# A change to a kernel

A Trainium2 kernel in raw Bass. Each change is traced through the code before it is run; then its result is given, and at the end why.

## The inputs

The reference program's inputs, by name, type and shape:

~~~text
x: float32 [1, 256, 256]
ctx_768: float32 [1, 4096, 192]
mask_1x1xSxS2_bk0: bool [1, 1, 256, 4096]
L0_xattn_ln_gamma: float32 [256]
L0_xattn_ln_beta: float32 [256]
L0_xattn_Wq: float32 [256, 1024]
L0_xattn_Wkv: float32 [192, 2048]
L0_xattn_Wo: float32 [1024, 256]
L0_xattn_bo: float32 [256]
L0_attn_Wqkv_w: float32 [768, 256]
L0_attn_Wqkv_b: float32 [768]
L0_attn_proj: float32 [24, 16]
L0_attn_out_w: float32 [256, 256]
L0_attn_out_b: float32 [256]
L0_ffn_w_q: float32 [2048, 256]
L0_ffn_keys: float32 [8, 64, 2, 128]
L0_ffn_expert_down: float32 [4096, 256]
L0_ffn_expert_up: float32 [4096, 256]
L0_ffn_norm_w: float32 [256]
L1_xattn_Wq: float32 [256, 256]
L1_xattn_bq: float32 [256]
L1_xattn_Wk: float32 [192, 256]
L1_xattn_bk: float32 [256]
L1_xattn_Wv: float32 [192, 256]
L1_xattn_bv: float32 [256]
L1_attn_wq: float32 [256, 256]
L1_attn_bq: float32 [256]
L1_attn_wk: float32 [256, 256]
L1_attn_bk: float32 [256]
L1_attn_wv: float32 [256, 256]
L1_attn_bv: float32 [256]
L1_attn_wo: float32 [256, 256]
L1_attn_bo: float32 [256]
L1_ffn_W_gate_router: float32 [256, 8]
L1_ffn_expert_bias: float32 [8]
L1_ffn_Wg: float32 [8, 256, 192]
L1_ffn_Wu: float32 [8, 256, 192]
L1_ffn_Wd: float32 [8, 192, 256]
L1_ffn_Wg_s: float32 [256, 192]
L1_ffn_Wu_s: float32 [256, 192]
L1_ffn_Wd_s: float32 [192, 256]
~~~

## The kernel

This version passes the check below. Parts that the changes do not touch are left out, as marked.

~~~python
from contextlib import ExitStack
import numpy as np
import concourse.bass as bass
from concourse import mybir
STAGES = 6
ACT = mybir.ActivationFunctionType
ALU = mybir.AluOpType
AX = mybir.AxisListType
F32 = mybir.dt.float32
F32R = mybir.dt.float32r
BF16 = mybir.dt.bfloat16
U32 = mybir.dt.uint32
I32 = mybir.dt.int32
U8 = mybir.dt.uint8
P = 128
T = 256
TT = T // P
D = 256
DC = D // P
# ... lines 20 to 22 left out
NBLK = S2 // BLK
# ... lines 24 to 26 left out
LH, LM = 16, 24
EXPERTS = 4096
ET = EXPERTS // P
EH, NK = 8, 64
GS = 16
# ... lines 32 to 37 stand in the diff
ROWS = ["L0_xattn_bo", "L0_attn_v_b", "L0_attn_out_b", "L1_attn_bv", "L1_attn_bo"]
class Chain:
    def __init__(self, eng, sem):
        self.eng, self.sem, self.n = eng, sem, 0
    def __call__(self, ins):
        self.n += 1
        ins.then_inc(self.sem, 1)
        self.eng.wait_ge(self.sem, self.n)
def build(nc, a, out):
    with ExitStack() as ctx:
        def sb(name, shape, dt=F32):
            return ctx.enter_context(nc.sbuf_tensor(name, shape, dt))
        def at_end(name, shape, back):
            return nc.alloc_sbuf_tensor_at(name, shape, F32R, offset=nc.sbuf_base - 4 * back)
        def sem(name):
            return ctx.enter_context(nc.semaphore(name))
        bank = [ctx.enter_context(nc.psum_tensor(f"bank{i}", [P, 512], F32)) for i in range(8)]
        ident = sb("ident", [P, P])
        turns = sb("turns", [P, XH])
        ones = sb("ones", [P, P])
# ... lines 58 to 70 left out
            return columns[:, k:k + 1]
        def row(name):
            k = ROWS.index(name) * D
# ... lines 74 to 81 stand in the diff
            return keys_in_u[:, (h - 8) * BLK:(h - 7) * BLK] if h < XH - 1 else keys_in_qT[:, :]
        v_blk = region_a[:, 4096:8192].rearrange("p (t n) -> p t n", t=KT_PER)
        wkv = region_a[:, 8192:12288].rearrange("p (c n) -> p c n", c=2)
        wq = region_a[:, 12288:14336].rearrange("p (c n) -> p c n", c=2)
        o_acc = region_g[:, 0:2048].rearrange("p (t n) -> p t n", t=TT)
        prob = region_g[:, 2048:4096].rearrange("p (b t k) -> p b t k", b=2, t=TT)
        probT = region_g[:, 4096:6144].rearrange("p (b t k) -> p b t k", b=2, t=TT)
        mask_w = region_g[:, 6144:8192]
        oT = region_g[:, 2048:4096].rearrange("p (c n) -> p c n", c=8)
        wo = sb("wo", [P, 8, D])
        qT = sb("qT", [P, 8, T])
        keys_in_qT = at_end("keys_in_qT", [P, BLK], 8 * T)
        qT_flat = qT[:, :, :].rearrange("p m q -> p (m q)")
        region_u = sb("region_u", [P, 8192])
        keys_in_u = at_end("keys_in_u", [P, 7 * BLK], 8192 - 4224)
        region_d = sb("region_d", [P, 8192])
# ... lines 98 to 107 left out
        def part(region, at, size):
            return region[:, at:at + size]
# ... lines 110 to 113 left out
        fq = part(region_a, 4096, 1024).rearrange("p (t h m) -> p t h m", t=TT, h=LH)
        fk = part(region_a, 5120, 1024).rearrange("p (t h m) -> p t h m", t=TT, h=LH)
        fqT = part(region_a, 6144, 1024).rearrange("p (c n) -> p c n", c=4)
        fkT = part(region_a, 7168, 1024).rearrange("p (c n) -> p c n", c=4)
        mixed0 = part(region_a, 8192, 4096).rearrange("p (h i) -> p h i", h=LH)
        mixed1 = part(region_a, 12288, 2048).rearrange("p (h i) -> p h i", h=LH)
        s2 = part(region_g, 0, 1024).rearrange("p (b t k) -> p b t k", b=2, t=TT)
        p2 = part(region_g, 1024, 1024).rearrange("p (b t k) -> p b t k", b=2, t=TT)
        p2T = part(region_g, 2048, 1024).rearrange("p (b k) -> p b k", b=2)
        v2 = part(region_g, 3072, TT * LH * 32).rearrange("p (t h d) -> p t h d", t=TT, h=LH)
        lin = part(region_g, 4672, TT * D).rearrange("p (t h d) -> p t h d", t=TT, h=LH)
# ... lines 125 to 138 stand in the diff
        hidden = region_g[:, :].rearrange("p (h t) -> p h t", h=ET)
        hot_lo = part(region_a, 0, GS * P).bitcast(BF16).rearrange("p (b l s) -> p b l s", b=2, s=GS)
        hot_hi = part(region_a, 2048, 3 * GS * ET).bitcast(BF16).rearrange("p (b w h s) -> p b w h s", b=2, w=3, s=GS)
# ... lines 142 to 147 left out
        top = part(region_a, 5632, TT * 2 * EH * 8).rearrange("p (t g k) -> p t g k", t=TT, g=2 * EH)
        top_i = part(region_a, 5888, TT * 2 * EH * 8).bitcast(U32).rearrange("p (t g k) -> p t g k", t=TT, g=2 * EH)
        top_f = part(region_a, 6144, TT * 2 * EH * 8).rearrange("p (t g k) -> p t g k", t=TT, g=2 * EH)
# ... lines 151 to 184 left out
        w5 = wo[:, :, :].rearrange("p c n -> p (c n)").rearrange("p (w c n) -> p w c n", w=4, c=DC)
        q5T = part(region_g, 0, 512).rearrange("p (c n) -> p c n", c=DC)
        k5T = part(region_g, 512, 512).rearrange("p (c n) -> p c n", c=DC)
        v5 = part(region_g, 1024, 512).rearrange("p (t n) -> p t n", t=TT)
        s5 = part(region_g, 1536, 512).rearrange("p (t n) -> p t n", t=TT)
        p5 = part(region_g, 2048, 512).rearrange("p (t n) -> p t n", t=TT)
        p5T = part(region_g, 2560, 512)
        keep5 = part(region_g, 6016, 512).rearrange("p (t n) -> p t n", t=TT)
        fill5 = part(region_g, 6528, 512).rearrange("p (t n) -> p t n", t=TT)
# ... lines 194 to 206 stand in the diff
        qk_bias = sb("qk_bias", [P, 8])
        q_ls = sb("q_ls", [P, TT, LH])
        k_ls = sb("k_ls", [P, TT, LH])
        k_max = sb("k_max", [P, LH])
        k_stab = sb("k_stab", [P, LH])
        nm2 = sb("nm2", [P, TT, LH])
        sum2 = sb("sum2", [P, TT, LH])
        stat = sb("stat", [P, 4, TT, LH])
        ctx_a = sb("ctx_a", [P, BLK])
        ctx_b = sb("ctx_b", [P, BLK])
        ctx_b_rest = at_end("ctx_b_rest", [P, BLK], BLK)
# ... lines 218 to 232 left out
        x_in, weights_in, mask_in, small_in, wkv_in, wo_in = (
            sem(n) for n in ("x_in", "weights_in", "mask_in", "small_in", "wkv_in", "wo_in"))
        ctx_landed, ctx_free = sem("ctx_landed"), sem("ctx_free")
        dve_step, act_step = sem("dve_step"), sem("act_step")
        consts_set = sem("consts_set")
        blocks_seen, blocks_counted, range_set = sem("blocks_seen"), sem("blocks_counted"), sem("range_set")
        xn_ready, xnT_psum, xnT_ready = sem("xn_ready"), sem("xnT_psum"), sem("xnT_ready")
        q_psum, q_ready = sem("q_psum"), sem("q_ready")
        wkv_upper_set, wkv_split, ctx_split, q_split, q_twice, k_upper_set, k_split, ctx_upper_set = (
            sem(n) for n in ("wkv_upper_set", "wkv_split", "ctx_split", "q_split", "q_twice", "k_upper_set", "k_split",
                             "ctx_upper_set"))
        bias_ready, k_psum, v_psum, v_ready = (
            sem(n) for n in ("bias_ready", "k_psum", "v_psum", "v_ready"))
        s_ready, nm_blk_ready, nm_ready, diff_ready, prob_ready, alpha_ready = (
            sem(n) for n in ("s_ready", "nm_blk_ready", "nm_ready", "diff_ready", "prob_ready", "alpha_ready"))
        pT_psum, pT_ready0, pT_ready1, o_psum, o_added = (
            sem(n) for n in ("pT_psum", "pT_ready0", "pT_ready1", "o_psum", "o_added"))
        l_scaled, run_kept = sem("l_scaled"), sem("run_kept")
        o_normed, oT_psum, oT_ready, y_psum, x_ready = (
            sem(n) for n in ("o_normed", "oT_psum", "oT_ready", "y_psum", "x_ready"))
        var_ready, rstd_ready = sem("var_ready"), sem("rstd_ready")
        stored = sem("stored")
        late_w_in, ctxT_in, ctx_rows_in, masks5_in, moe_in, moe_small_in = (
            sem(n) for n in ("late_w_in", "ctxT_in", "ctx_rows_in", "masks5_in", "moe_in", "moe_small_in"))
        q4_psum, q4_ready, qk4_psum, qk4_ready = (
            sem(n) for n in ("q4_psum", "q4_ready", "qk4_psum", "qk4_ready"))
        s4_psum, nm4_ready, diff4_ready, p4_ready, alpha4_ready, p4T_psum, p4T_ready0, p4T_ready1, o4_psum, o4_added = (
            sem(n) for n in ("s4_psum", "nm4_ready", "diff4_ready", "p4_ready", "alpha4_ready", "p4T_psum",
                             "p4T_ready0", "p4T_ready1", "o4_psum", "o4_added"))
        v5_ready = sem("v5_ready")
        o4_normed, o4T_psum, o4T_ready, ones4_set = (
            sem(n) for n in ("o4_normed", "o4T_psum", "o4T_ready", "ones4_set"))
# ... lines 265 to 270 stand in the diff
        up_in = sem("up_in")
        sim_in, experts_in, wsim_psum, wsim_ready, iota_in = (
            sem(n) for n in ("sim_in", "experts_in", "wsim_psum", "wsim_ready", "iota_in"))
        sim_psum, down_psum, gelu_ready, chosen_ready, chosenT_psum = (
            sem(n) for n in ("sim_psum", "down_psum", "gelu_ready", "chosen_ready", "chosenT_psum"))
        hit_ready, hot_ready, mixw_psum, hidden_ready = (
            sem(n) for n in ("hit_ready", "hot_ready", "mixw_psum", "hidden_ready"))
        lin_in, norm_done = sem("lin_in"), sem("norm_done")
        qk2_psum, q2_ready, k2_ready, v2_psum, v2_ready = (
            sem(n) for n in ("qk2_psum", "q2_ready", "k2_ready", "v2_psum", "v2_ready"))
        fq_psum, fk_psum, k_maxed, k_stab_ready, fq_arg, fk_arg, fq_ready, fk_ready = (
            sem(n) for n in ("fq_psum", "fk_psum", "k_maxed", "k_stab_ready", "fq_arg", "fk_arg", "fq_ready", "fk_ready"))
        k2_diag_zero, k2_diag_in, fq_diag_zero, fq_diag_in, pvT_ready, hvT_ready, turned_psum = (
            sem(n) for n in ("k2_diag_zero", "k2_diag_in", "fq_diag_zero", "fq_diag_in", "pvT_ready", "hvT_ready",
                             "turned_psum"))
        s2_psum, s2_ready, p2_ready, p2T_psum, p2T_ready, pv2_psum = (
            sem(n) for n in ("s2_psum", "s2_ready", "p2_ready", "p2T_psum", "p2T_ready", "pv2_psum"))
        fT_psum, fqT_ready, fkT_ready, mix_psum, mix_ready, hv_psum = (
            sem(n) for n in ("fT_psum", "fqT_ready", "fkT_ready", "mix_psum", "mix_ready", "hv_psum"))
        gap_ready, gap_exp, att_ready, attT_psum, attT_ready = (
            sem(n) for n in ("gap_ready", "gap_exp", "att_ready", "attT_psum", "attT_ready"))
# ... lines 292 to 302 left out
        def layer_norm(dve, step, src, dst, after=None, meanwhile=None):
# ... lines 304 to 309 left out
            nc.vector.tensor_scalar(var[:, :], mv[:, :, 1], EPS_OF_NORM[norms[0]], None, ALU.add).then_inc(var_ready, 1)
# ... lines 311 to 347 left out
        def _(sp):
# ... lines 349 to 351 left out
            sp.dma_start(ident[:, :], a["ident"]).then_inc(small_in, 16)
# ... lines 353 to 361 left out
            first = sp.value_load(rng_i[0:1, 0:1], min_val=0, max_val=NBLK - 1)
# ... lines 363 to 368 left out
            with sp.Fori(0, n_blocks) as i:
                sp.wait_ge(ctx_free, i + 1)
                load_block(within(sp, first + i))
            sp.dma_start(wo[:, :, :], a["Wo"].rearrange("(c p) n -> p c n", p=P)).then_inc(wo_in, 16)
            for dst, name in ((wqk2, "wqk2"), (wv2, "wv2"), (wo2, "wo2")):
                sp.dma_start(dst, a[name].rearrange("(c p) n -> p c n", p=P)).then_inc(lin_in, 16)
            for dst, name in ((proj, "proj"), (minus_half, "minus_half"), (mixT, "mixT"), (qk_bias[:, :], "qk_bias")):
# ... lines 376 to 406 stand in the diff
                sp.dma_start(wq4, a["wq4"].rearrange("(c p) n -> p c n", p=P)).then_inc(late_w_in, 16)
                sp.dma_start(wk4T, a["wk4T"].rearrange("(c p) n -> p c n", p=P)).then_inc(late_w_in, 16)
                sp.dma_start(wv4a, a["wv4"][0:P]).then_inc(late_w_in, 16)
# ... lines 410 to 414 left out
            if STAGES >= 5:
                for w, name in enumerate(("wq5", "wk5", "wv5", "wo5")):
                    sp.dma_start(w5[:, w], a[name].rearrange("(c p) n -> p c n", p=P)).then_inc(late_w_in, 16)
                sp.wait_ge(x_ready, 3)
                sp.dma_start(keep5, a["keep5"].rearrange("p (t n) -> p t n", t=TT)).then_inc(masks5_in, 16)
                sp.dma_start(fill5, a["fill5"].rearrange("p (t n) -> p t n", t=TT)).then_inc(masks5_in, 16)
            if STAGES >= 6:
                sp.dma_start(wr6, a["wr6"].rearrange("(c p) n -> p c n", p=P)).then_inc(moe_small_in, 16)
                sp.dma_start(ebias6, a["ebias6"].partition_broadcast(P)).then_inc(moe_small_in, 16)
                sp.dma_start(iota6, a["iota"][:, 0:MOE]).then_inc(moe_small_in, 16)
                sp.dma_start(owner6, a["owner6"]).then_inc(moe_small_in, 16)
# ... lines 426 to 429 left out
                sp.dma_start(wd6[0:FALL - full * P, full], a["wd6"][full * P:FALL]).then_inc(moe_in, 16)
            sp.wait_ge(x_ready, STAGES)
# ... lines 432 to 434 left out
        def _(pe):
# ... lines 436 to 521 left out
            for c in range(8):
                for t in range(TT):
                    mm = nc.tensor.transpose(bank[c // 2][:, (c % 2) * T + t * P:(c % 2) * T + (t + 1) * P],
                                             o_acc[:, t, c * P:(c + 1) * P], ident[:, :])
# ... lines 526 to 529 left out
            for t in range(TT):
                dst = bank[4][:, t * D:(t + 1) * D]
                nc.tensor.matmul(dst, lhsT=ones[0:1, :], rhs=row("L0_xattn_bo"), start=True, stop=False)
                for c in range(8):
                    mm = nc.tensor.matmul(dst, lhsT=oT[:, c, t * P:(t + 1) * P], rhs=wo[:, c, :],
                                          start=False, stop=c == 7)
# ... lines 536 to 544 stand in the diff
                                          lhsT=wqk2[:, c, m * P:(m + 1) * P], rhs=xnT[:, c, :],
                                          start=c == 0, stop=c == DC - 1)
                if m % 2:
                    mm.then_inc(qk2_psum, 1)
            for t in range(TT):
                dst = bank[6][:, t * D:(t + 1) * D]
                nc.tensor.matmul(dst, lhsT=ones[0:1, :], rhs=row("L0_attn_v_b"), start=True, stop=False)
# ... lines 552 to 555 left out
            for x2, sq, ready, psum, first in ((q2T, q2sq, q2_ready, fq_psum, 0), (k2T, k2sq, k2_ready, fk_psum, 2)):
                pe.wait_ge(ready, 5)
# ... lines 558 to 566 left out
            def scores2(h):
                if h >= 2:
                    pe.wait_ge(s2_ready, h - 1)
# ... lines 570 to 572 left out
                mm.then_inc(s2_psum, 1)
            def turn2(h):
# ... lines 575 to 577 left out
                for j in range(TT):
                    for t in range(TT):
                        mm = nc.tensor.transpose(bank[6 + h % 2][:, (2 * j + t) * P:(2 * j + t + 1) * P],
                                                 p2[:, h % 2, t, j * P:(j + 1) * P], ident[:, :])
                mm.then_inc(p2T_psum, 1)
            def head_rows(banks, h):
                return banks[h // 8][32 * (h % 4):32 * (h % 4) + 32, (h // 4 % 2) * T:(h // 4 % 2 + 1) * T]
            def values2(h):
                pe.wait_ge(p2T_ready, h + 1)
                for j in range(TT):
# ... lines 588 to 593 stand in the diff
                if h < LH:
                    scores2(h)
                if 1 <= h <= LH:
# ... lines 597 to 615 stand in the diff
                    pe.wait_ge(mix_ready, 3 * (c - 1))
                for k in range(2):
                    nc.tensor.matmul(bank[own[k]][:, :], lhsT=fkT[:, c, 0:P],
                                     rhs=fq_diag[:, c, 2 * k:2 * k + 2, :].rearrange("p g n -> p (g n)"),
                                     start=True, stop=True).then_inc(mix_psum, 1)
                nc.tensor.matmul(bank[own[2]][:, :], lhsT=fkT[:, c, P:T], rhs=fq_diag[:, c, :, P:T],
                                 start=True, stop=True).then_inc(mix_psum, 1)
# ... lines 623 to 629 left out
            def turn_back(src, first):
                for t in range(TT):
                    for c in range(4):
                        mm = nc.tensor.transpose(bank[first + t][:, c * P:(c + 1) * P], src[:, c, t * P:(t + 1) * P],
                                                 ident[:, :])
# ... lines 635 to 640 stand in the diff
            products(3)
            mixed_values(2)
            turn_back(pvT, 6)
            mixed_values(3)
            pe.wait_ge(hvT_ready, 2)
            turn_back(hvT, 0)
# ... lines 647 to 663 stand in the diff
                        mm = nc.tensor.matmul(bank[2 + 2 * t + half][:, :], lhsT=xnT[:, c, t * P:(t + 1) * P],
                                              rhs=w_sim[:, c, half * 512:(half + 1) * 512],
                                              start=c == 0, stop=c == DC - 1)
                    mm.then_inc(sim_psum, 1)
            pe.wait_ge(experts_in, 32)
            for e in range(ET):
# ... lines 670 to 672 left out
                for c in range(DC):
                    mm = nc.tensor.matmul(bank[(6, 7, 0, 1)[b % 4]][:, (e % 2) * T:(e % 2 + 1) * T],
                                          lhsT=downT[:, c, e * P:(e + 1) * P], rhs=xnT[:, c, :],
# ... lines 676 to 817 left out
            pe.wait_ge(moe_small_in, 64)
# ... lines 819 to 826 left out
            def gate_and_up(m):
# ... lines 828 to 836 left out
                        mm.then_inc(psum, 1)
                if m == 0:
                    pe.wait_ge(w6_ready, 1)
# ... lines 840 to 847 stand in the diff
                n = rows_of(m)
                pe.wait_ge(h6_ready, m + 1)
                for t in range(TT):
                    mm = nc.tensor.matmul(bank[(7, 0)[t]][:, 0:D], lhsT=h6[0:n, m, t * P:(t + 1) * P],
                                          rhs=wd6[0:n, m, :], start=m == 0, stop=m == FT - 1)
                if m == FT - 1:
                    mm.then_inc(y_psum, 1)
            for m in range(FT + 1):
                if m < FT:
# ... lines 857 to 860 left out
        def _(act):
# ... lines 862 to 867 left out
            for j in range(4):
                two = slice(2 * j, 2 * j + 2)
                act.wait_ge(q_psum, j + 1)
                nc.scalar.activation(qT[:, two, :], bank[2 + j][:, :].rearrange("p (m q) -> p m q", m=2),
                                     ACT.Copy, scale=XD ** -0.5).then_inc(q_ready, 1)
# ... lines 873 to 875 left out
                for s in range(2):
                    own, other = slice(64 * s, 64 * s + 64), slice(64 * (1 - s), 64 * (1 - s) + 64)
                    nc.scalar.copy(q_upper[other, two, s, :], qT[own, two, :]).then_inc(q_twice, 1)
            act.wait_ge(range_set, 1)
            n_blocks = act.value_load(rng_i[0:1, 1:2], min_val=1, max_val=NBLK)
            with act.Fori(0, n_blocks) as i:
                base = act.snap(i * XH)
                base8 = act.snap(i * 8)
                for j in range(8):
# ... lines 885 to 888 left out
                    nc.scalar.copy(keys_of(2 * j + 1)[64:128], bank[2 * (j % 2)][64:128, :]).then_inc(k_upper_set, 1)
# ... lines 890 to 902 left out
                def copy_pT(h):
# ... lines 904 to 906 left out
                    nc.scalar.copy(probT[:, h % 2, 1, :], bank[5][:, :]).then_inc(pT_ready1, 1)
# ... lines 908 to 912 left out
            for j in range(0, 4, 2):
                act.wait_ge(oT_psum, j + 1)
                nc.scalar.copy(oT[:, 2 * j:2 * j + 2, :],
                               bank[j][:, :].rearrange("p (m q) -> p m q", m=2)).then_inc(oT_ready, 1)
# ... lines 917 to 922 stand in the diff
                act.wait_ge(qk2_psum, 3 + m // 2)
                ins = nc.scalar.activation(k2T[:, m, :], bank[4 + m // 2][:, (m % 2) * T:(m % 2 + 1) * T], ACT.Identity,
# ... lines 925 to 934 stand in the diff
                    act.wait_ge(p2T_psum, h - 1)
                for t in range(TT):
                    nc.scalar.activation(p2[:, h % 2, t, :], s2[:, h % 2, t, :], ACT.Exp, scale=-1.0,
                                         bias=nm2[:, t, h:h + 1], accum_out=sum2[:, t, h:h + 1]).then_inc(p2_ready, 1)
            def copy_p2T(h):
# ... lines 940 to 942 left out
                nc.scalar.copy(p2T[:, h % 2, :], bank[6 + h % 2][:, :]).then_inc(p2T_ready, 1)
            def two_chunks(b):
                return bank[b][:, :].rearrange("p (c n) -> p c n", c=2)
            for h in range(LH + 1):
                if h < LH:
# ... lines 948 to 962 stand in the diff
                act.wait_ge(hv_psum, 2 * k + 2)
                nc.scalar.copy(hvT[:, 2 * k:2 * k + 2, :], two_chunks((3, 5)[k])).then_inc(hvT_ready, 1)
            act.wait_ge(attT_psum, 1)
            nc.scalar.copy(attT[:, 0, :], bank[0][:, 0:T]).then_inc(attT_ready, 1)
            if STAGES < 3:
# ... lines 968 to 977 stand in the diff
            for b in range(ET // 2):
                act.wait_ge(down_psum, b + 1)
# ... lines 980 to 982 left out
            if STAGES < 4:
# ... lines 984 to 986 left out
            nc.scalar.copy(xnT[:, 0, :], bank[0][:, 0:T]).then_inc(xnT_ready, 1)
            act.wait_ge(qk4_psum, 1)
            nc.scalar.copy(qk_a, bank[3][:, 0:T]).then_inc(qk4_ready, 1)
# ... lines 990 to 1000 left out
            def copy_p4T(u):
# ... lines 1002 to 1004 left out
                nc.scalar.copy(p4T[:, u % 2, 0:512], bank[4][:, :]).then_inc(p4T_ready0, 1)
# ... lines 1006 to 1011 left out
            nc.scalar.copy(o4T_a, bank[0][:, 0:T]).then_inc(o4T_ready, 1)
# ... lines 1013 to 1016 left out
            nc.scalar.copy(xnT[:, 0, :], bank[0][:, 0:T]).then_inc(xnT_ready, 1)
            act.wait_ge(qkv5_psum, 2)
            for m in range(DC):
                nc.scalar.activation(k5T[:, m, :], bank[4][:, m * T:(m + 1) * T], ACT.Identity,
                                     bias=column("L1_attn_bk", m)).then_inc(qkv5_ready, 1)
# ... lines 1022 to 1026 left out
            nc.scalar.copy(attT[:, 0, :], bank[2][:, 0:T]).then_inc(attT_ready, 1)
# ... lines 1028 to 1031 left out
            nc.scalar.copy(xnT[:, 0, :], bank[0][:, 0:T]).then_inc(xnT_ready, 1)
# ... lines 1033 to 1042 left out
        def _(dve):
            step = Chain(dve, dve_step)
            nc.vector.memset(ones[:, :], 1.0).then_inc(consts_set, 1)
# ... lines 1046 to 1078 left out
            nc.vector.tensor_scalar(xnT[:, 1, :], bank[7][:, 0:T], column("L0_xattn_ln_gamma", 1), column("L0_xattn_ln_beta", 1),
                                    ALU.mult, ALU.add).then_inc(xnT_ready, 1)
            dve.wait_ge(wkv_upper_set, 1)
            nc.vector.tensor_copy(wkv_parts[0:64], wkv[0:64, 1, :]).then_inc(wkv_split, 1)
            nc.vector.tensor_tensor(wkv_parts[64:128], wkv[64:128, 1, :], wkv_upper.bitcast(F32),
                                    ALU.subtract).then_inc(wkv_split, 1)
# ... lines 1085 to 1092 left out
            first = dve.value_load(rng_i[0:1, 0:1], min_val=0, max_val=NBLK - 1)
            n_blocks = dve.value_load(rng_i[0:1, 1:2], min_val=1, max_val=NBLK)
            mask_b = mask_w.bitcast(U8).rearrange("p (t k) -> p t k", t=TT)
            with dve.Fori(0, n_blocks) as i:
# ... lines 1097 to 1104 left out
                nc.vector.tensor_scalar(bias_h[:, :, :], mask_b[:, :, bass.ds(at, BLK)], -1.0, -MASKED,
                                        ALU.add, ALU.mult).then_inc(bias_ready, 1)
# ... lines 1107 to 1113 left out
                def maxima(h):
# ... lines 1115 to 1125 left out
                    nc.vector.tensor_tensor(m_diff[:, h, :], nm_new[:, h, :], nm_run[:, h, :],
                                            ALU.subtract).then_inc(diff_ready, 1)
# ... lines 1128 to 1148 left out
                nc.vector.tensor_tensor(l_run[:, :, :], l_run[:, :, :], alpha[:, :, :], ALU.mult).then_inc(l_scaled, 1)
# ... lines 1150 to 1168 left out
            nc.vector.tensor_tensor(x_res[:, :, :], x_res[:, :, :],
                                    bank[4][:, :].rearrange("p (t d) -> p t d", t=TT), ALU.add).then_inc(x_ready, 1)
            dve.wait_ge(x_ready, 1)
# ... lines 1172 to 1181 left out
            for m in range(4):
                dve.wait_ge(qk2_psum, 1 + m // 2)
                nc.vector.tensor_scalar(q2T[:, m, :], bank[2 + m // 2][:, (m % 2) * T:(m % 2 + 1) * T], 0.5,
                                        qk_bias[:, m:m + 1], ALU.mult, ALU.add).then_inc(q2_ready, 1)
            dve.wait_ge(q2_ready, 4)
            nc.vector.tensor_tensor(q2sq, q2T, q2T, ALU.mult).then_inc(q2_ready, 1)
# ... lines 1188 to 1192 left out
            for t in range(TT):
                dve.wait_ge(fq_psum, t + 1)
                step(nc.vector.tensor_reduce(q_ls[:, t, :], features(t), AX.X, ALU.max))
                nc.vector.tensor_tensor(fq[:, t, :, 0:LM], features(t),
                                        q_ls[:, t, :].unsqueeze(2).to_broadcast([P, LH, LM]), ALU.subtract
                                        ).then_inc(fq_arg, 1)
            for t in range(TT):
                dve.wait_ge(fk_psum, t + 1)
# ... lines 1201 to 1204 left out
            for t in range(TT):
                nc.vector.tensor_tensor(fk[:, t, :, 0:LM], features(2 + t),
                                        k_stab[:, :].unsqueeze(2).to_broadcast([P, LH, LM]), ALU.subtract
                                        ).then_inc(fk_arg, 1)
            for h in range(LH):
                dve.wait_ge(s2_psum, h + 1)
                if h >= 2:
                    dve.wait_ge(p2_ready, 2 * h - 2)
                for t in range(TT):
                    ins = nc.vector.tensor_tensor_reduce(s2[:, h % 2, t, :], bank[4 + h % 2][:, t * T:(t + 1) * T],
# ... lines 1215 to 1224 stand in the diff
            ins.then_inc(gap_ready, 1)
            for c in range(4):
                own = (6, 7, 2) if c % 2 == 0 else (0, 1, 4)
                for k in range(2):
                    dve.wait_ge(mix_psum, 3 * c + k + 1)
                    nc.vector.tensor_tensor(mixed0[:, 4 * c + 2 * k:4 * c + 2 * k + 2, :],
                                            bank[own[k]][:, :].rearrange("p (h i) -> p h i", h=2),
                                            mixT[:, 0:T].unsqueeze(1).to_broadcast([P, 2, T]), ALU.mult
                                            ).then_inc(mix_ready, 1)
                dve.wait_ge(mix_psum, 3 * c + 3)
# ... lines 1235 to 1239 left out
            dve.wait_ge(p2_ready, 2 * LH)
# ... lines 1241 to 1264 left out
            nc.vector.tensor_tensor(x_res[:, :, :], x_res[:, :, :],
                                    bank[2][:, :].rearrange("p (t d) -> p t d", t=TT), ALU.add).then_inc(x_ready, 1)
            dve.wait_ge(x_ready, 2)
# ... lines 1268 to 1279 left out
            for t in range(TT):
                nc.vector.tensor_scalar(xn[:, t], xn[:, t], rstd[:, t:t + 1], None, ALU.mult).then_inc(xn_ready, 1)
# ... lines 1282 to 1370 left out
            nc.vector.tensor_tensor(x_res[:, :, :], x_res[:, :, :],
                                    bank[6][:, :].rearrange("p (t d) -> p t d", t=TT), ALU.add).then_inc(x_ready, 1)
            dve.wait_ge(x_ready, 3)
# ... lines 1374 to 1385 left out
            for m in range(DC):
                nc.vector.tensor_scalar(q4T[:, m, :], bank[2][:, m * T:(m + 1) * T], column("L1_xattn_bq", m), None,
                                        ALU.add).then_inc(q4_ready, 1)
# ... lines 1389 to 1409 left out
            def add_values4(u):
# ... lines 1411 to 1413 left out
                nc.vector.scalar_tensor_tensor(o4[:, t, :], o4[:, t, :], alpha4[:, u:u + 1], bank[6 + u % 2][:, 0:CD],
                                               ALU.mult, ALU.add).then_inc(o4_added, 1)
# ... lines 1416 to 1432 left out
            for t in range(TT):
                nc.vector.tensor_scalar(o4[:, t, :], o4[:, t, :], l4[:, t:t + 1], None, ALU.mult).then_inc(o4_normed, 1)
# ... lines 1435 to 1437 left out
            nc.vector.tensor_tensor(x_res[:, :, :], x_res[:, :, :],
                                    bank[2][:, :].rearrange("p (t d) -> p t d", t=TT), ALU.add).then_inc(x_ready, 1)
            dve.wait_ge(x_ready, 4)
# ... lines 1441 to 1446 left out
            for m in range(DC):
                nc.vector.tensor_scalar(q5T[:, m, :], bank[3][:, m * T:(m + 1) * T], column("L1_attn_bq", m),
                                        D ** -0.5, ALU.add, ALU.mult).then_inc(qkv5_ready, 1)
# ... lines 1450 to 1461 left out
            for t in range(TT):
                ins = nc.vector.tensor_scalar(att_flat[:, t], bank[1][:, t * D:(t + 1) * D], l4[:, t:t + 1], None, ALU.mult)
# ... lines 1464 to 1467 left out
            nc.vector.tensor_tensor(x_res[:, :, :], x_res[:, :, :],
                                    bank[4][:, :].rearrange("p (t d) -> p t d", t=TT), ALU.add).then_inc(x_ready, 1)
            dve.wait_ge(x_ready, 5)
            if STAGES < 6:
# ... lines 1472 to 1477 stand in the diff
            dve.wait_ge(router_exp, 1)
            score, biased, best2, chosen1, weight = (r6[:, k, :, 0:MOE] for k in (0, 1, 2, 3, 5))
            step(nc.vector.tensor_scalar(score, score, 1.0, None, ALU.add))
            step(nc.vector.reciprocal(score, score))
            step(nc.vector.tensor_tensor(biased, score, ebias6.unsqueeze(1).to_broadcast([P, TT, MOE]), ALU.add))
# ... lines 1483 to 1492 left out
            for t in range(TT):
                ins = nc.vector.scalar_tensor_tensor(chosen1[:, t], iota6, best2[:, t, 1:2], chosen1[:, t],
                                                     ALU.is_equal, ALU.add)
            step(ins)
            step(nc.vector.tensor_tensor(chosen1, chosen1, score, ALU.mult))
            step(nc.vector.tensor_reduce(r6_s[:, :], chosen1, AX.X, ALU.add))
            step(nc.vector.tensor_scalar(r6_s[:, :], r6_s[:, :], 1e-20, None, ALU.add))
            step(nc.vector.reciprocal(r6_s[:, :], r6_s[:, :]))
            for t in range(TT):
# ... lines 1502 to 1508 stand in the diff
                dve.wait_ge(silu_ready, m + 1)
                step(nc.vector.tensor_tensor(h6[0:n, m, :], bank[5 + m % 2][0:n, 0:T], silu6[0:n, m % 2, :], ALU.mult))
                nc.vector.tensor_tensor(h6[0:n, m, :], bank[5 + m % 2][0:n, T:2 * T], h6[0:n, m, :], ALU.mult
                                        ).then_inc(h6_ready, 1)
            dve.wait_ge(y_psum, 6)
            for t in range(TT):
                ins = nc.vector.tensor_tensor(x_res[:, t], x_res[:, t], bank[(7, 0)[t]][:, 0:D], ALU.add)
            ins.then_inc(x_ready, 1)
        @block.gpsimd
        def _(pool):
            pool.wait_ge(q_split, 8)
            for s in range(2):
                own, other = slice(64 * s, 64 * s + 64), slice(64 * (1 - s), 64 * (1 - s) + 64)
                for half in (own, other):
                    nc.gpsimd.tensor_tensor(q_rest[half, :, s, :], qT[own, :, :], q_upper[own, :, s, :].bitcast(F32),
                                            ALU.subtract).then_inc(q_twice, 1)
            if STAGES < 2:
# ... lines 1526 to 1539 stand in the diff
    f = {k: np.asarray(v) for k, v in i.items()}
    f["L0_attn_v_b"] = f["L0_attn_Wqkv_b"][2 * D:]
    wqk = np.zeros((D, 2 * LH, 32), np.float32)
    wqk[:, :, :16] = f["L0_attn_Wqkv_w"][:2 * D].T.reshape(D, 2 * LH, 16)
    bqk = np.zeros((2 * LH, 32), np.float32)
    bqk[:, :16] = f["L0_attn_Wqkv_b"][:2 * D].reshape(2 * LH, 16)
    proj, minus_half = np.zeros((4, 32, 4, 32), np.float32), np.zeros((4, 32, 4, 32), np.float32)
# ... lines 1547 to 1549 left out
    query, key = np.arange(T)[:, None], np.arange(T)[None, :]
    window = (key <= query) & (key >= query - 128)
    mixT = ((key <= query) - 0.25 * window).T.astype(np.float32)
    a = {
# ... lines 1554 to 1559 left out
        "wqk2": wqk.reshape(D, -1), "wv2": np.ascontiguousarray(f["L0_attn_Wqkv_w"][2 * D:].T),
        "wo2": np.ascontiguousarray(f["L0_attn_out_w"].T), "qk_bias": np.ascontiguousarray(bqk.reshape(8, P).T),
        "proj": proj.reshape(P, P),
        "w_q": f["L0_ffn_w_q"], "keysT": np.ascontiguousarray(f["L0_ffn_keys"].transpose(3, 0, 2, 1).reshape(P, -1)),
        "downT": np.ascontiguousarray(f["L0_ffn_expert_down"].T), "up": f["L0_ffn_expert_up"],
        "ctx": f["ctx_768"][0], "wq4": f["L1_xattn_Wq"],
        "wk4T": np.concatenate([f["L1_xattn_Wk"].T, f["L1_xattn_bk"][:, None]], axis=1),
        "wv4": np.concatenate([f["L1_xattn_Wv"], f["L1_xattn_bv"][None]], axis=0),
        "wq5": f["L1_attn_wq"], "wk5": f["L1_attn_wk"], "wv5": f["L1_attn_wv"], "wo5": f["L1_attn_wo"],
        "wr6": f["L1_ffn_W_gate_router"], "ebias6": f["L1_ffn_expert_bias"],
        "wg6": np.concatenate([f["L1_ffn_Wg"].transpose(1, 0, 2).reshape(D, -1), f["L1_ffn_Wg_s"]], axis=1),
# ... lines 1571 to 1577 stand in the diff
        "mixT": np.concatenate([mixT[:P], mixT[P:, P:]], axis=1),
        "ident": np.eye(P, dtype=np.float32),
        "block_numbers": np.stack([np.arange(NBLK) - NBLK, np.arange(NBLK) + 1]).astype(np.float32),
# ... lines 1581 to 1594 left out
~~~

## The check

Each version is built for the chip and then run in the instruction-level simulator with its race detector on. The run must end, and the outputs must be finite and agree with the reference within bounds. A version can fail by a data race, a semaphore race, a deadlock, NaN or inf, wrong values, a read of memory that it has not written, or a refusal by the build. The simulator fills memory that was never written with NaN and refuses most reads of bytes that still belong to an earlier tile. The race detector takes semaphore waits and drains, with what follows from them, as order. Queue order serves between TensorE's matmuls and transposes, except in the row-tile case below; on another engine it does not order a compute instruction's write after an earlier compute instruction's read, whatever the distance. It also counts as data races, when nothing orders them, two engines on one PSUM bank and 32-partition quadrant, reads included; two matmuls from different row tiles of one tiling mode into one bank and quadrant; and two Pool instructions in which different Q7 cores both read or both write the same 16 partitions, the cores being counted from each operand's start partition. A wait on an engine's compute instruction covers its earlier compute instructions. Most reads of SBUF or PSUM bytes last written under another tensor's name are refused, padding included.

## Change 1, to the kernel above

~~~diff
--- before.py
+++ after.py
@@ -32,6 +32,7 @@
 FF, MOE = 192, 8
 FALL = (MOE + 1) * FF
 FT = (FALL + P - 1) // P
+OWNERS = 32 + MOE + 1
 UNITS = 2 * S2 // 1024
 COLUMNS = ["L0_xattn_ln_gamma", "L0_xattn_ln_beta", "L0_ffn_norm_w", "L1_xattn_bq", "L1_attn_bq", "L1_attn_bk"]
 EPS_OF_NORM = [1e-5] * 4 + [1e-6] + [1e-5] * 3
@@ -74,8 +75,10 @@
             return rows[0:1, k:k + D]
         region_a = sb("region_a", [P, 14336])
         keys_in_a = at_end("keys_in_a", [P, 8 * BLK], 14336)
+        owner6_r = at_end("owner6_r", [P, FALL], 14336 - FT * D)
         wkv_parts = at_end("wkv_parts", [P, 2048], 14336 - 8192 - 2048)
         region_g = sb("region_g", [P, 8192])
+        w6T = at_end("w6T", [P, T], 8192 - 512 - FT * T)
         def keys_of(h):
             if h < 8:
                 return keys_in_a[:, h * BLK:(h + 1) * BLK]
@@ -125,14 +128,13 @@
         pvT = part(region_g, 5184, 1024).rearrange("p (c n) -> p c n", c=4)
         hvT = part(region_g, 6208, 1024).rearrange("p (c n) -> p c n", c=4)
         k2_diag = part(region_a, 8192, 4096).rearrange("p (c g n) -> p c g n", c=4, g=4)
-        fq_diag = part(region_a, 0, 4096).rearrange("p (c g n) -> p c g n", c=4, g=4)
+        fq_diag = part(region_d, 0, 4096).rearrange("p (c g n) -> p c g n", c=4, g=4)
         att = part(region_g, 4160, TT * D).rearrange("p (t h d) -> p t h d", t=TT, h=LH)
         att_flat = part(region_g, 4160, TT * D).rearrange("p (t n) -> p t n", t=TT)
         attT = sb("attT", [P, DC, T])
         ctx_b_upper = at_end("ctx_b_upper", [P, BLK], DC * T)
-        w_q_half = [t.rearrange("p (g d) -> p g d", g=EH) for t in (
-            qT_flat, wo[:, :, :].rearrange("p c n -> p (c n)"))]
-        keysT = part(region_u, 4224, 1024)
+        w_q3 = part(region_d, 0, 4096).rearrange("p (g d) -> p g d", g=2 * EH)
+        keysT = part(region_d, 4096, 1024)
         downT = region_d[:, :].rearrange("p (c e) -> p c e", c=DC)
         up = region_u[:, :].rearrange("p (h d) -> p h d", h=ET)
         w_sim = sb("w_sim", [P, DC, 2 * EH * NK])
@@ -194,13 +196,12 @@
         wg6 = part(region_u, 0, DC * FALL).rearrange("p (c n) -> p c n", c=DC)
         wu6 = part(region_u, DC * FALL, DC * FALL).rearrange("p (c n) -> p c n", c=DC)
         wd6 = part(region_a, 0, FT * D).rearrange("p (m n) -> p m n", m=FT)
-        owner6 = part(region_a, FT * D, FALL)[0:MOE + 1]
+        owner6 = part(region_a, FT * D, FALL)[0:OWNERS]
         wr6 = part(region_a, FT * D + FALL, DC * MOE).rearrange("p (c n) -> p c n", c=DC)
         ebias6 = part(region_a, FT * D + FALL + 16, MOE)
         iota6 = part(region_a, FT * D + FALL + 24, MOE)
         silu6 = part(region_g, 0, 2 * T).rearrange("p (b n) -> p b n", b=2)
         h6 = part(region_g, 512, FT * T).rearrange("p (m n) -> p m n", m=FT)
-        w6T = part(region_g, 512 + FT * T, T)[0:MOE + 1]
         r6 = sb("r6", [P, 6, TT, MOE + 1])
         r6_i = sb("r6_i", [P, TT, 8], U32)
         r6_s = sb("r6_s", [P, TT])
@@ -265,6 +266,7 @@
         qkv5_psum, qkv5_ready, s5_psum, s5_ready, p5_ready, p5T_psum, p5T_ready, o5_psum = (
             sem(n) for n in ("qkv5_psum", "qkv5_ready", "s5_psum", "s5_ready", "p5_ready", "p5T_psum", "p5T_ready",
                              "o5_psum"))
+        owner6_ready = sem("owner6_ready")
         router_psum, router_exp, w6_ready, w6T_psum, w6T_ready, gate_psum, up6_psum, silu_ready, h6_ready = (
             sem(n) for n in ("router_psum", "router_exp", "w6_ready", "w6T_psum", "w6T_ready", "gate_psum", "up6_psum",
                              "silu_ready", "h6_ready"))
@@ -376,31 +378,28 @@
                 sp.dma_start(dst, a[name]).then_inc(lin_in, 16)
             sp.dma_start(band, a["band"].rearrange("p (t k) -> p t k", t=TT)).then_inc(lin_in, 16)
             if STAGES >= 3:
-                w_q = a["w_q"].rearrange("(g p) d -> p g d", p=P)
                 sp.wait_ge(o_normed, 1)
+                sp.dma_start(w_q3, a["w_q"].rearrange("(g p) d -> p g d", p=P)).then_inc(sim_in, 16)
                 sp.dma_start(keysT, a["keysT"]).then_inc(sim_in, 16)
-                sp.dma_start(w_q_half[0], w_q[:, 0:EH]).then_inc(sim_in, 16)
-                sp.wait_ge(x_ready, 1)
-                sp.dma_start(w_q_half[1], w_q[:, EH:2 * EH]).then_inc(sim_in, 16)
-                for c in range(DC):
-                    sp.dma_start(downT[:, c], a["downT"][c * P:(c + 1) * P]).then_inc(experts_in, 16)
             if STAGES >= 2:
                 sp.wait_ge(k2_diag_zero, 1)
                 sp.wait_ge(k2_ready, 4)
                 for g in range(4):
                     own = slice(32 * g, 32 * g + 32)
                     sp.dma_start(k2_diag[own, :, g, :], k2T[own, :, :]).then_inc(k2_diag_in, 16)
-                sp.wait_ge(fq_diag_zero, 2)
+                sp.wait_ge(fq_diag_zero, 1)
                 sp.wait_ge(fqT_ready, 2)
                 for g in range(4):
                     own = slice(32 * g, 32 * g + LM)
                     sp.dma_start(fq_diag[own, :, g, :], fqT[own, :, :]).then_inc(fq_diag_in, 16)
             if STAGES >= 3:
+                sp.wait_ge(mix_psum, 12)
+                for c in range(DC):
+                    sp.dma_start(downT[:, c], a["downT"][c * P:(c + 1) * P]).then_inc(experts_in, 16)
+            if STAGES >= 3:
                 sp.wait_ge(x_ready, 2)
                 sp.dma_start(iota, a["iota"]).then_inc(iota_in, 16)
                 for c in range(2):
-                    if c == 1:
-                        sp.wait_ge(wsim_psum, 4)
                     sp.dma_start(up[:, c * 16:(c + 1) * 16], a["up"].rearrange("(h l) d -> l h d", l=P)[:, c * 16:(c + 1) * 16]
                                  ).then_inc(up_in, 16)
             if STAGES >= 4:
@@ -536,9 +535,18 @@
             mm.then_inc(y_psum, 1)
             if STAGES < 2:
                 return
+            pe.wait_ge(sim_in, 32)
+            for c in range(DC):
+                for g in range(2 * EH):
+                    mm = nc.tensor.matmul(bank[(3, 5, 6, 7)[2 * c + g // EH]][:, (g % EH) * NK:(g % EH + 1) * NK],
+                                          lhsT=w_q3[:, g, c * P:(c + 1) * P], rhs=keysT[:, g * NK:(g + 1) * NK],
+                                          start=True, stop=True)
+                    if g % EH == EH - 1:
+                        mm.then_inc(wsim_psum, 1)
             turn_xn(pe, 2, (bank[0], bank[1]))
             pe.wait_ge(lin_in, 128)
             pe.wait_ge(xnT_ready, 4)
+            pe.wait_ge(wsim_ready, 4)
             for m in range(8):
                 for c in range(DC):
                     mm = nc.tensor.matmul(bank[2 + m // 2][:, (m % 2) * T:(m % 2 + 1) * T],
@@ -588,6 +596,15 @@
                     mm = nc.tensor.matmul(head_rows((bank[2], bank[3]), h), lhsT=v2[:, j, h, :],
                                           rhs=p2T[:, h % 2, j * T:(j + 1) * T], start=j == 0, stop=j == TT - 1)
                 mm.then_inc(pv2_psum, 1)
+            def turn_features(f):
+                for c in range(4):
+                    for t in range(TT):
+                        mm = nc.tensor.transpose(bank[c // 2][:, (c % 2) * T + t * P:(c % 2) * T + (t + 1) * P],
+                                                 f[:, t, 4 * c:4 * c + 4, :].rearrange("p h m -> p (h m)"), ident[:, :])
+                    if c % 2:
+                        mm.then_inc(fT_psum, 1)
+            pe.wait_ge(fq_ready, 2)
+            turn_features(fq)
             pe.wait_ge(v2_ready, 1)
             pe.wait_ge(k2_diag_in, 64)
             for h in range(LH + 2):
@@ -597,19 +614,15 @@
                     turn2(h - 1)
                 if h == 2:
                     pe.wait_ge(fk_arg, 2)
+                if h == 3:
+                    pe.wait_ge(fk_ready, 2)
+                    pe.wait_ge(fqT_ready, 2)
+                    turn_features(fk)
                 if h >= 2:
                     values2(h - 2)
-            for f, ready, banks in ((fq, fq_ready, (0, 1)), (fk, fk_ready, (4, 5))):
-                pe.wait_ge(ready, 2)
-                for c in range(4):
-                    for t in range(TT):
-                        mm = nc.tensor.transpose(bank[banks[c // 2]][:, (c % 2) * T + t * P:(c % 2) * T + (t + 1) * P],
-                                                 f[:, t, 4 * c:4 * c + 4, :].rearrange("p h m -> p (h m)"), ident[:, :])
-                    if c % 2:
-                        mm.then_inc(fT_psum, 1)
             pe.wait_ge(fq_diag_in, 64)
             pe.wait_ge(fkT_ready, 2)
-            pe.wait_ge(pvT_ready, 2)
+            pe.wait_ge(pvT_ready, 1)
             def products(c):
                 own = (6, 7, 2) if c % 2 == 0 else (0, 1, 4)
                 if c >= 2:
@@ -635,6 +648,7 @@
                 mm.then_inc(turned_psum, 1)
             products(0)
             products(1)
+            pe.wait_ge(pvT_ready, 2)
             mixed_values(0)
             products(2)
             mixed_values(1)
@@ -647,17 +661,8 @@
             turn_and_project(pe, 1, att_flat, (bank[0], bank[1]), wo2, row("L0_attn_out_b"), bank[2])
             if STAGES < 3:
                 return
-            pe.wait_ge(sim_in, 48)
-            for c in range(DC):
-                for g in range(2 * EH):
-                    mm = nc.tensor.matmul(bank[3 + 2 * c + g // EH][:, (g % EH) * NK:(g % EH + 1) * NK],
-                                          lhsT=w_q_half[g // EH][:, g % EH, c * P:(c + 1) * P],
-                                          rhs=keysT[:, g * NK:(g + 1) * NK], start=True, stop=True)
-                    if g % EH == EH - 1:
-                        mm.then_inc(wsim_psum, 1)
             turn_xn(pe, 3, (bank[0], bank[1]))
             pe.wait_ge(xnT_ready, 6)
-            pe.wait_ge(wsim_ready, 4)
             for t in range(TT):
                 for half in range(2):
                     for c in range(DC):
@@ -840,8 +845,10 @@
                     for t in range(TT):
                         mm = nc.tensor.transpose(bank[2][0:MOE + 1, t * P:(t + 1) * P], r6[:, 5, t, :], ident[:, :])
                     mm.then_inc(w6T_psum, 1)
-                    pe.wait_ge(w6T_ready, 1)
-                mm = nc.tensor.matmul(bank[5 + m % 2][0:n, T:2 * T], lhsT=owner6[:, m * P:m * P + n], rhs=w6T,
+                    pe.wait_ge(w6T_ready, 2)
+                    pe.wait_ge(owner6_ready, 1)
+                mm = nc.tensor.matmul(bank[5 + m % 2][0:n, T:2 * T], lhsT=owner6_r[0:OWNERS, m * P:m * P + n],
+                                      rhs=w6T[0:OWNERS, :],
                                       start=True, stop=True)
                 mm.then_inc(up6_psum, 1)
             def down(m):
@@ -917,6 +924,10 @@
             if STAGES < 2:
                 return
             rstd_by_exp(act, 3)
+            for k in range(4):
+                act.wait_ge(wsim_psum, k + 1)
+                nc.scalar.copy(w_sim[:, k // 2, (k % 2) * 512:(k % 2 + 1) * 512], bank[(3, 5, 6, 7)[k]][:, :]
+                               ).then_inc(wsim_ready, 1)
             act.wait_ge(xnT_psum, 2)
             nc.scalar.copy(xnT[:, 0, :], bank[0][:, 0:T]).then_inc(xnT_ready, 1)
             for m in range(4):
@@ -925,10 +936,18 @@
                                            bias=qk_bias[:, 4 + m:5 + m], scale=0.5).then_inc(k2_ready, 1)
             act.wait_ge(k2_ready, 4)
             nc.scalar.activation(k2sq, k2T, ACT.Square).then_inc(k2_ready, 1)
-            for arg, ready, f in ((fq_arg, fq_ready, fq), (fk_arg, fk_ready, fk)):
+            def exp_features(arg, ready, f):
                 for t in range(TT):
                     act.wait_ge(arg, t + 1)
                     nc.scalar.activation(f[:, t, :, 0:LM], f[:, t, :, 0:LM], ACT.Exp).then_inc(ready, 1)
+            def copy_features(first, fT, ready):
+                for k in range(2):
+                    act.wait_ge(fT_psum, first + k)
+                    nc.scalar.activation(fT[:, 2 * k:2 * k + 2, :], bank[k][:, :].rearrange("p (c n) -> p c n", c=2),
+                                         ACT.Copy, bias=1e-4).then_inc(ready, 1)
+            exp_features(fq_arg, fq_ready, fq)
+            copy_features(1, fqT, fqT_ready)
+            exp_features(fk_arg, fk_ready, fk)
             def exps2(h):
                 act.wait_ge(s2_ready, h + 1)
                 if h >= 2:
@@ -948,15 +967,13 @@
                     exps2(h)
                 if h >= 1:
                     copy_p2T(h - 1)
+                if h == 4:
+                    copy_features(3, fkT, fkT_ready)
                 if h == LH // 2 + 2:
                     act.wait_ge(pv2_psum, LH // 2)
                     nc.scalar.copy(pvT[:, 0:2, :], two_chunks(2)).then_inc(pvT_ready, 1)
             act.wait_ge(pv2_psum, LH)
             nc.scalar.copy(pvT[:, 2:4, :], two_chunks(3)).then_inc(pvT_ready, 1)
-            for k in range(2):
-                act.wait_ge(fT_psum, 3 + k)
-                nc.scalar.activation(fkT[:, 2 * k:2 * k + 2, :], two_chunks(4 + k), ACT.Copy, bias=1e-4
-                                     ).then_inc(fkT_ready, 1)
             act.wait_ge(gap_ready, 1)
             nc.scalar.activation(stat[:, 1], stat[:, 0], ACT.Exp, scale=-1.0).then_inc(gap_exp, 1)
             for k in range(2):
@@ -968,10 +985,6 @@
                 return
             rstd_by_exp(act, 4)
             rstd_by_exp(act, 5)
-            for k in range(4):
-                act.wait_ge(wsim_psum, k + 1)
-                nc.scalar.copy(w_sim[:, k // 2, (k % 2) * 512:(k % 2 + 1) * 512], bank[3 + k][:, :]
-                               ).then_inc(wsim_ready, 1)
             act.wait_ge(xnT_psum, 3)
             nc.scalar.activation(xnT[:, 0, :], bank[0][:, 0:T], ACT.Copy, scale=column("L0_ffn_norm_w", 0)
                                  ).then_inc(xnT_ready, 1)
@@ -1215,10 +1228,7 @@
                                                          band[:, t, :], -1.0, 3e38, ALU.add, ALU.min,
                                                          accum_out=nm2[:, t, h:h + 1])
                 ins.then_inc(s2_ready, 1)
-            for k in range(2):
-                dve.wait_ge(fT_psum, 1 + k)
-                nc.vector.tensor_scalar(fqT[:, 2 * k:2 * k + 2, :], bank[k][:, :].rearrange("p (c n) -> p c n", c=2),
-                                        1e-4, None, ALU.add).then_inc(fqT_ready, 1)
+            dve.wait_ge(s2_ready, LH)
             step(nc.vector.tensor_tensor(stat[:, 0], nm2[:, :, :], q_ls[:, :, :], ALU.add))
             for t in range(TT):
                 ins = nc.vector.tensor_tensor(stat[:, 0, t], stat[:, 0, t], k_stab[:, :], ALU.add)
@@ -1472,6 +1482,7 @@
                 return
             layer_norm(dve, step, x_res, xn, after=xn_ready)
             nc.vector.memset(r6[:, 5, :, MOE:MOE + 1], 1.0)
+            step(nc.vector.memset(w6T[0:OWNERS, :], 0.0))
             dve.wait_ge(moe_small_in, 64)
             dve.wait_ge(xnT_psum, 6)
             nc.vector.tensor_copy(xnT[:, 1, :], bank[1][:, 0:T]).then_inc(xnT_ready, 1)
@@ -1502,7 +1513,10 @@
                 ins = nc.vector.tensor_scalar(weight[:, t], chosen1[:, t], r6_s[:, t:t + 1], None, ALU.mult)
             ins.then_inc(w6_ready, 1)
             dve.wait_ge(w6T_psum, 1)
-            nc.vector.tensor_copy(w6T, bank[2][0:MOE + 1, 0:T]).then_inc(w6T_ready, 1)
+            nc.vector.tensor_copy(w6T[0:MOE + 1, :], bank[2][0:MOE + 1, 0:T]).then_inc(w6T_ready, 1)
+            dve.wait_ge(w6T_ready, 1)
+            nc.vector.tensor_tensor(w6T[32:OWNERS, :], bank[2][0:MOE + 1, 0:T], w6T[0:MOE + 1, :].bitcast(F32),
+                                    ALU.subtract).then_inc(w6T_ready, 1)
             for m in range(FT):
                 n = min(P, FALL - m * P)
                 dve.wait_ge(up6_psum, m + 1)
@@ -1526,14 +1540,16 @@
                 return
             pool.wait_ge(x_ready, 1)
             nc.gpsimd.memset(part(region_a, 8192, 4096), 0.0).then_inc(k2_diag_zero, 1)
+            if STAGES >= 3:
+                pool.wait_ge(wsim_psum, 4)
+            nc.gpsimd.memset(part(region_d, 0, 4096), 0.0).then_inc(fq_diag_zero, 1)
             pool.wait_ge(k_maxed, 1)
             nc.gpsimd.partition_all_reduce(k_stab[:, :], k_max[:, :], P, bass.bass_isa.ReduceOp.max
                                            ).then_inc(k_stab_ready, 1)
-            pool.wait_ge(fk_psum, 2)
-            nc.gpsimd.memset(part(region_a, 2048, 2048), 0.0).then_inc(fq_diag_zero, 1)
-            pool.wait_ge(s2_psum, LH)
-            pool.wait_ge(k2_diag_in, 64)
-            nc.gpsimd.memset(part(region_a, 0, 2048), 0.0).then_inc(fq_diag_zero, 1)
+            if STAGES < 6:
+                return
+            pool.wait_ge(moe_small_in, 64)
+            nc.gpsimd.tensor_copy(owner6_r[0:OWNERS, :], owner6).then_inc(owner6_ready, 1)
 def by_tile(m):
     return m.astype(np.float32).reshape(TT, P, T).transpose(1, 0, 2).reshape(P, -1)
 def laid_out(i):
@@ -1571,7 +1587,8 @@
         "wu6": np.concatenate([f["L1_ffn_Wu"].transpose(1, 0, 2).reshape(D, -1), f["L1_ffn_Wu_s"]], axis=1),
         "wd6": np.concatenate([f["L1_ffn_Wd"].reshape(-1, D), f["L1_ffn_Wd_s"]], axis=0),
         "keep5": by_tile(key > query + 1), "fill5": by_tile(np.where(key > query + 1, 0, -1e9)),
-        "owner6": (np.arange(FALL)[None] // FF == np.arange(MOE + 1)[:, None]).astype(np.float32),
+        "owner6": np.where(np.arange(OWNERS)[:, None] < 32, np.arange(FALL)[None] // FF == np.arange(OWNERS)[:, None],
+                           np.arange(FALL)[None] // FF == np.arange(OWNERS)[:, None] - 32).astype(np.float32),
         "iota": np.tile(np.arange(P, dtype=np.float32), (P, 1)),
         "minus_half": minus_half.reshape(P, P),
         "band": by_tile(np.where(window, 0, -10000.0)),
~~~

### Trace

1. The hunks, in order.
 - OWNERS = 32+8+1 = 41.
 - New F32R names: owner6_r over region_a, w6T over region_g.
 - fq_diag, w_q3 and keysT move to region_d; w_q_half goes. owner6 has 41 rows; the old w6T part goes; owner6_ready is added.
 - SP: w_q3 and keysT load after o_normed 1. One fq_diag_zero suffices. downT waits for mix_psum 12. The wsim_psum wait before up goes.
 - PE: the w_sim product moves ahead of stage 2 (banks 3,5,6,7). fq turns before the head loop, fk at h==3, both in banks 0,1. The pvT_ready wait is split. The owner matmul takes K=41.
 - ACT: w_sim copies move up, and ACT copies both fqT and fkT.
 - DVE: fqT copies go, s2_ready LH is awaited, w6T is zeroed and split in two.
 - Pool: one fq_diag memset, plus a rounding copy of owner6. Host: 41 owner rows.

2. Offsets. FALL = 9*192 = 1728 and FT = 14. owner6_r stands 10752 words before region_a's end, at word 3584 = FT*D, exactly owner6. w6T stands 4096 before region_g's end, at word 4096 = 512+14*256, just after h6. Each call follows its own region's `sb`, as the neighbouring `at_end` lines do. No space is added.

3. Does the w_sim product find its data? SP waits `o_normed, 1`, then two DMAs raise sim_in to 32, and PE waits 32. w_q3 is words 0-4095 of region_d and keysT is 4096-5119, all under region_d. Who used region_d before? Its stage 1 views are left out. o_normed follows the last o_acc accumulation, hence PE's block matmuls. Before the change downT covered all of region_d after x_ready 1, so no value could live there into stage 2. Nothing printed reads it between o_normed and x_ready 1.

4. Are banks 3,5,6,7 free? y is in bank 4. Bank 3 held oT chunks 6 and 7; the y matmuls consume all eight oT chunks, so those copies had to be awaited (the wait itself is left out). Bank 5 is read by the probT copy, whose pT_ready1 feeds the values. The stage 1 bank lines for 6 and 7 are mostly left out; o_normed ends that accumulation. Counts: c=0,g=7 gives 1 (bank 3), g=15 gives 2 (bank 5), c=1 gives 3 and 4 (banks 6, 7). ACT k=0..3 reads the same list into w_sim[k//2, half k%2]. PE waits `wsim_ready, 4` before qk2 fills banks 2-5 and v fills bank 6.

5. Can that start deadlock? ACT runs rstd_by_exp(3) first, fed by DVE after y_psum, which PE raises before waiting on sim_in. SP issues the sim loads before its k2 waits. Pool zeroes k2_diag after x_ready 1, then waits wsim_psum 4, which needs only PE and SP. k_maxed follows. No cycle closes.

6. fq_diag. The Pool memset of words 0-4095 follows wsim_psum 4, so PE's w_q3 reads are over, and sim_in was complete. SP waits fq_diag_zero 1 and fqT_ready 2, then four DMAs write rows 32g..32g+23; PE waits fq_diag_in 64. Rows 24-31 keep the zeros. downT overwrites after mix_psum 12, which is four chunks of three products, the last reader. experts_in 32 still guards its use. `up` needs no wsim wait since keysT has left region_u.

7. fq turn. PE waits fq_ready 2, which follows ACT's exps, which follow fq_arg 2, DVE's last read of features(0) and features(1). The line that places features in banks is left out; `first` 0 and 2, and the kept fk_arg wait before values enter bank 2, fit banks 0,1 for q and 2,3 for k. ACT awaits fT_psum 1 and 2 before the fk exps; PE has no need of fk then. fqT lies at region_a 6144-7167, fkT at 7168-8191, apart from fq, fk and k2_diag. The writer of feature padding past LM is not printed.

8. Head loop by hand. PE h=2 waits fk_arg 2, reached through Pool's k_stab. PE h=3: scores2(3), turn2(2), then fk_ready 2 and fqT_ready 2, then fk into banks 0,1 (fT_psum 3 and 4), then values2(1). ACT exps2(3) needs only s2_ready 4 and p2T_psum 2. ACT h=4: exps2(4) needs s2_ready 5, from PE's scores2(4); copy_p2T(3) needs turn2(3), also PE h=4; then fT_psum 3 and 4 are already met. PE never waits on fkT in the loop. At h=17 values2(15) ends with p2T_ready 16.

9. Products with pvT_ready 1. products(0) writes 6,7,2: p2T_ready 16 frees 6 and 7, and pvT_ready 1 frees bank 2. products(1) writes 0,1,4: fkT_ready 2 frees 0 and 1; bank 4's last DVE read precedes s2_ready 15, implied by p2T_ready 16. ACT may still read bank 3, which no product touches; `pvT_ready, 2` stands before mixed_values(0). DVE's gap sum reads nm2 after `s2_ready, LH`, replacing the order the fT waits gave.

10. Stage 3 keeps its meaning. The sim matmuls read w_sim, ordered since wsim_ready 4. Whether another name shares w_sim's bytes during stage 2 is in left-out lines.

11. owner6_r. Four DMAs make moe_small_in 64; Pool copies 41 rows onto themselves, rounding, with no PSUM operand, each core on its own partitions. PE waits owner6_ready 1. The host array has rows 0-8 and 32-40 as indicators and 9-31 zero, since FALL//FF tops out at 8.

12. w6T. Are rows 9-31 written under that name? `step(nc.vector.memset(w6T[0:OWNERS, :], 0.0))` writes them. Then rows 0-8 get the rounded weight, w6T_ready 1 is awaited, and rows 32-40 get bank 2 minus it: one PSUM and one SBUF input, both at partition 0, output at 32. The Trainium skill limits VectorE to one PSUM tensor input, which holds. PE waits w6T_ready 2, covering the memset too. High plus low reproduces the weight, so rounding costs little.

13. Is the memset too early? Old w6T was written after w6T_psum; this one follows layer_norm 6, after x_ready 5, which follows y and all of stage 5. Printed stage 5 views at 4096-4351 are none; h6 ends at 4096. xn's place is left out; no printed view puts it there. The matmul has K=41 from row 0, so no second row-tile position enters banks 5 and 6.

14. No fault is found. The riskiest new access is the fk transpose into banks 0,1 inside the head loop, closed by `pe.wait_ge(fqT_ready, 2)`; next is the early w6T memset, ordered by x_ready 5. The forecast is a pass, with doubt left for the unseen views of region_d, w_sim and xn.

Verdict before the run: it passes the check (chance of passing: 77 in 100).

### Result

The version was refused by the build.

~~~text
AssertionError: memset: ap has dtype dt.float32r, which MEMSET cannot write (the compiler back end fails NEFF generation with NCC_IXCG864, an ISA check); memset a float32 bitcast of the access pattern instead, ap.bitcast(dt.float32), which fills it with the constant's float32 bits (a float32r matmul truncates the low 12 mantissa bits of whatever the tile holds)
  line 1609, in kernel: build(nc, aps, out)
  line 1055, in build: @block.vector
  line 1485, in _: step(nc.vector.memset(w6T[0:OWNERS, :], 0.0))
~~~

## Trying a fix

The message names a memset whose output access pattern has dtype float32r, which MEMSET cannot write. Its line 1485 is the added `step(nc.vector.memset(w6T[0:OWNERS, :], 0.0))`; lines 1055 and 1609 are only the enclosing vector block and the call of `build`. The change made `w6T` with `at_end`, and `at_end` allocates every tensor as F32R, so the slice has that dtype. The memset zeroes rows 0 to 40 so that rows 9 to 31 hold defined zeros for the 41-row matmul. A repair has to keep that zeroing under the name `w6T`, which a memset through `region_g` would not. A float32 bitcast of the same slice does this, and the bits of 0.0 lose nothing when truncated. No other printed memset writes an `at_end` tensor: the two Pool memsets go through `part`.

~~~diff
--- before.py
+++ after.py
@@ -1483,5 +1483,5 @@
             layer_norm(dve, step, x_res, xn, after=xn_ready)
             nc.vector.memset(r6[:, 5, :, MOE:MOE + 1], 1.0)
-            step(nc.vector.memset(w6T[0:OWNERS, :], 0.0))
+            step(nc.vector.memset(w6T[0:OWNERS, :].bitcast(F32), 0.0))
             dve.wait_ge(moe_small_in, 64)
             dve.wait_ge(xnT_psum, 6)
~~~

The bitcast gives MEMSET a float32 output over the same bytes and the same tensor name, as `w6T[0:MOE + 1, :].bitcast(F32)` already does for a read. Counts, waits and space stay as they were. The build stopped before any simulation, so a race or a name fault in the left-out views of `region_d`, `w_sim` or `xn` could still appear, as could a refusal of the rounding copy. A pass is likelier than not. Chance of passing: 77 in 100.

The patched version passed the check.

The pass confirms that the bitcast memset builds and that rows 9 to 31 are defined when the 41-row matmul reads them; the patched version was not run on a chip. The patch cures the fault for the check, with the same rows, name, wait and count. It gives up no overlap and no part of the change. The rounding copy and the moved banks passed only together. No printed line shows another place to mend.

## Why change 1 failed

The rule comes from the message alone: MEMSET has no float32r output, and the same bytes may be filled through a float32 view. Before the change `w6T` was a part of `region_g`, which `sb` makes F32 by default, and no printed line memset it. Its nine rows were all written by the copy from bank 2, so no fill was needed.

On a chip. The build refuses this version, so no program exists and nothing reaches a chip.

The trace in hindsight. Step 12 went wrong. It asked only whether rows 9 to 31 are written under that name, and step 13 then asked only whether that memset came too early. Neither asked whether MEMSET may write the tensor's dtype, although step 1 had recorded "New F32R names". The printed `return nc.alloc_sbuf_tensor_at(name, shape, F32R, offset=nc.sbuf_base - 4 * back)` shows the dtype. The operand `w6T[0:MOE + 1, :].bitcast(F32)`, three statements after the bank 2 transposes are awaited, also showed that this tensor needs a view where float32 is meant.

Step 13's sentence "Printed stage 5 views at 4096-4351 are none" is false: stage 5 writes `att_flat`, which is `part(region_g, 4160, TT * D)`, words 4160 to 4671, and so overlaps `w6T`. This is not the refused fault. The step's order still stands, since the memset comes after `dve.wait_ge(x_ready, 5)` and stage 5's sum into `x_res` is built from that view; the patched version passed with it. Step 11's reason "FALL//FF tops out at 8" is false as written: 1728 // 192 is 9. The array divides `np.arange(FALL)`, whose last entry is 1727, so the quotient tops out at 8, and rows 9 to 31 are zero as the step says. Step 2's arithmetic, 10752, 3584 and 4096, recounts correctly.

To carry over. When a change gives a buffer a float32r tensor name, check every instruction that writes it against that dtype: this build refuses a memset of a float32r access pattern, while the patched version fills the same rows through a float32 bitcast.
